# A change to a kernel

A Trainium2 kernel in Tile. Each change is traced through the code before it is run; then its result is given, and at the end why.

## The inputs

From the reference program:

~~~python
kernel_name = 'mk_gps_d1_gnn_r16_1fc262'
~~~

The reference program's inputs, by name, type and shape:

~~~text
x: float32 [3125, 256]
src: int32 [100000]
dst: int32 [100000]
L0_gnn_theta_w: float32 [256, 256]
L0_gnn_theta_b: float32 [256]
L0_gnn_phi_w: float32 [256, 256]
L0_gnn_phi_b: float32 [256]
L0_mix_w_qkv: float32 [1536, 256]
L0_mix_w_out: float32 [256, 512]
L0_mix_b_out: float32 [256]
L0_ffn_Wr: float32 [256, 8]
L0_ffn_br: float32 [8]
L0_ffn_ln_g: float32 [8, 256]
L0_ffn_ln_b: float32 [8, 256]
L0_ffn_W1: float32 [8, 256, 1024]
L0_ffn_b1: float32 [8, 1024]
L0_ffn_W2: float32 [8, 1024, 256]
L0_ffn_b2: float32 [8, 256]
~~~

## The kernel

This version passes the check below. Parts that the changes do not touch are left out, as marked.

~~~python
from contextlib import ExitStack
import concourse.bass as bass
import concourse.tile as tile
from concourse import mybir
from concourse._compat import with_exitstack
from concourse.masks import make_identity
F32 = mybir.dt.float32
BF16 = mybir.dt.bfloat16
I32 = mybir.dt.int32
I16 = mybir.dt.int16
U32 = mybir.dt.uint32
AF = mybir.ActivationFunctionType
OP = mybir.AluOpType
AX = mybir.AxisListType
PSUM = bass.MemoryType.PSUM
DRAM = bass.MemoryType.DRAM
P = 128
N = 3125
NT = 25
NP = NT * P
TAIL = N - (NT - 1) * P
D = 256
NE = 100000
T = 782
EP = P * T
HEADS, DH = 8, 64
INNER = HEADS * DH
E = 8
H = 1024
FC = H // P
SM = 4 + FC
EPS = 1e-5
NEG = -1.0e38
GROUPS = ((12, 25), (6, 12), (1, 6), (0, 1))
STEPS = (240, 161, 228, 153)
CAPS = (512, 256, 256)
G = len(GROUPS)
COL = [sum(STEPS[:g]) for g in range(G + 1)]
W = 8
WN = 4
LAG, CARRIED, PER_MIX = 6, 4, 8
PER_TILE = (4, 5, 4, 6)
TICK = 1.25
ROWS = 256
KEYS = 391
KR = EP // KEYS
DUMP = NP
@with_exitstack
def gps_layer(ctx: ExitStack, tc: tile.TileContext, x, src, dst, thetaT, phiT, gbias, wq, wkvT,
              woT, bout, wr, br, small, w12, b2, out):
    nc = tc.nc
    keep = ctx.enter_context(tc.tile_pool(name="keep", bufs=1))
    dram = ctx.enter_context(tc.tile_pool(name="dram", bufs=1, space=DRAM))
    clock = {"now": 0.0, "edges": 0, "tasks": 0, "pe": 0.0}
    def on_pe(us):
        clock["pe"] = max(clock["pe"], clock["now"]) + us / TICK
    def row_index(ap):
        return bass.IndirectOffsetOnAxis(ap=ap, axis=0)
    issued = []
    ahead = []
    def behind(now):
        for a in now:
            for b in ahead:
                tc.add_manual_dep(a.ins, b.ins.name, mybir.DependencyInfo(
                    mybir.DependencyClass.NoSync, mybir.DependencyReason.DATA), reason="issue order")
        ahead[:] = now
        issued.extend(now)
    def gather(to, table, index):
        got = nc.gpsimd.indirect_dma_start(out=to, out_offset=None, in_=table, in_offset=row_index(index))
        behind([got])
    def scatter(*rows):
        put = []
        for table, index, of in rows:
            put.append(nc.gpsimd.indirect_dma_start(out=table, out_offset=row_index(index), in_=of, in_offset=None))
            for b in put[:-1]:
                tc.declare_no_dep(put[-1].ins, b.ins, reason="distinct rows")
        behind(put)
    b_d = dram.tile([NP, D], F32, name="b_d")
    s_d = dram.tile([EP + 1, D], F32, name="s_d")
    c_d = dram.tile([NP + P, D], F32, name="c_d")
    xs_d = [dram.tile([E * cap + 2 * P * (GROUPS[g][1] - GROUPS[g][0]), D], F32, name=f"xs_d{g}")
            for g, cap in enumerate(CAPS)]
    ys_d = [dram.tile([E * cap + 1, D], F32, name=f"ys_d{g}") for g, cap in enumerate(CAPS)]
    ident = keep.tile([P, P], F32, name="ident")
    make_identity(nc, ident)
    win = ExitStack()
    wide = win.enter_context(tc.tile_pool(name="win", bufs=WN))
    mm = win.enter_context(tc.tile_pool(name="mm", bufs=2, space=PSUM))
    early = ExitStack()
    ea = early.enter_context(tc.tile_pool(name="early", bufs=1))
    apart = ea.tile([P, P], I32, name="apart")
    nc.gpsimd.iota(apart, pattern=[[1, P]], base=0, channel_multiplier=-1)
    before = keep.tile([P, P], F32, name="before")
    nc.vector.tensor_scalar(before, apart, 0.0, None, op0=OP.is_gt)
    def to_next(pool, apart):
        one_more = pool.tile([P, P], F32, name="one_more")
        nc.vector.tensor_scalar(one_more, apart, -1.0, None, op0=OP.is_equal)
        wraps = pool.tile([P, P], F32, name="wraps")
        nc.vector.tensor_scalar(wraps, apart, float(P - 1), None, op0=OP.is_equal)
        return one_more, wraps
    following = to_next(ea, apart)
    one_less = ea.tile([P, P], F32, name="one_less")
    nc.vector.tensor_scalar(one_less, apart, 1.0, None, op0=OP.is_equal)
    wraps_b = ea.tile([P, P], F32, name="wraps_b")
    nc.vector.tensor_scalar(wraps_b, apart, float(1 - P), None, op0=OP.is_equal)
    ones = keep.tile([P, P], F32, name="ones")
    nc.vector.memset(ones, 1.0)
    count = keep.tile([P, E], F32, name="count")
    nc.gpsimd.iota(count, pattern=[[1, E]], base=0, channel_multiplier=0, allow_small_or_imprecise_dtypes=True)
    one_h = keep.tile([P, 1], BF16, name="one_h")
    nc.vector.memset(one_h, 1.0)
    node = keep.tile([P, NT], F32, name="node")
    nc.gpsimd.iota(node, pattern=[[P, NT]], base=0, channel_multiplier=1, allow_small_or_imprecise_dtypes=True)
    lane = node[:, 0:1]
    eps = keep.tile([P, 1], F32, name="eps")
    nc.vector.memset(eps, EPS)
    real = keep.tile([P, 1], F32, name="real")
    nc.vector.tensor_scalar(real, lane, float(TAIL), None, op0=OP.is_lt)
    dstI = ea.tile([P, T], I32, name="dstI")
    srcI = keep.tile([P, T], I32, name="srcI")
    cut = keep.tile([P, T], F32, name="cut")
    x_sb = keep.tile([P, NT, D], F32, name="x_sb")
    SPLIT = GROUPS[0][0]
    xn_lo = keep.tile([P, SPLIT, D], F32, name="xn_lo")
    xn_hi = keep.tile([P, NT - SPLIT, D], F32, name="xn_hi")
    def xn2(i):
        return xn_lo[:, i, :] if i < SPLIT else xn_hi[:, i - SPLIT, :]
    def xnT(i, c=None):
        rows = xn2(i).rearrange("p (c k) -> p c k", c=2)
        return rows if c is None else rows[:, c, :]
    end_i = keep.tile([P, NT], I32, name="end_i")
    carry_i = keep.tile([P, G], I32, name="carry_i")
    through = keep.tile([P, G, P], BF16, name="through")
    am_w = keep.tile([P, 2, 2 * D], F32, name="am_w")
    bias = keep.tile([1, 2 * D], F32, name="bias")
    wr_sb = keep.tile([P, 2, E], F32, name="wr_sb")
    br_sb = keep.tile([1, E], F32, name="br_sb")
    b2_sb = keep.tile([E, D], F32, name="b2_sb")
    sm = keep.tile([P, SM, E], F32, name="sm")
    bad = keep.tile([P, G], F32, name="bad")
    share = keep.tile([P, 2, NT], F32, name="share")
    slot_i = keep.tile([P, 2, NT], I32, name="slot_i")
    from_i = keep.tile([P, 2, NT], I32, name="from_i")
    full = keep.tile([P, E], F32, name="full")
    nc.vector.memset(bad, 0.0)
    def rows_of(of, g):
        return of[P * COL[g]:P * COL[g + 1]].rearrange("(p t) -> p t", t=STEPS[g])
    x_rows = x[0:(NT - 1) * P].rearrange("(i p) d -> p i d", p=P)
    def load_x():
        nc.vector.memset(x_sb[:, NT - 1, :], 0.0)
        for i0 in range(0, NT - 1, 6):
            nc.sync.dma_start(x_sb[:, i0:i0 + 6, :], x_rows[:, i0:i0 + 6, :])
        nc.sync.dma_start(x_sb[0:TAIL, NT - 1, :], x[(NT - 1) * P:N])
    def moments(pool, of, n):
        st = pool.tile([P, nc.vector.BN_STATS_DIM], F32, name=f"st{n}")
        nc.vector.bn_stats(st, of)
        mv = pool.tile([P, nc.vector.BN_AGGR_DIM], F32, name=f"mv{n}")
        nc.vector.bn_aggr(mv, st)
        return mv[:, 0:1], mv[:, 1:2]
    def normalize(to, of, mean, rs):
        nc.vector.tensor_scalar(to, of, mean, rs, op0=OP.subtract, op1=OP.mult)
    def norm_stages(work, ps, i, wb=None, b_rows=None, held=None):
        mean, var = moments(work, x_sb[:, i, :], 0)
        rs = work.tile([P, 1], F32, name="rs")
        nc.scalar.activation(rs, var, AF.Sqrt, bias=eps)
        yield
        nc.vector.reciprocal(rs, rs)
        xn = work.tile([P, D], F32, name="xn")
        normalize(xn, x_sb[:, i, :], mean, rs)
        tr = ps.tile([P, 2, P], F32, name="tr")
        for c in range(2):
            nc.tensor.transpose(tr[:, c, :], xn[:, c * P:(c + 1) * P], ident)
        yield
        nc.scalar.copy(xnT(i), tr)
        yield
        if wb is not None:
            bp = ps.tile([P, D], F32, name="bp")
            for c in range(2):
                nc.tensor.matmul(bp, xnT(i, c), wb[:, c, :], start=(c == 0), stop=(c == 1))
            yield
            if i % 5 == 0:
                held["bt"] = work.tile([P, 5, D], F32, name="bt", bufs=2)
            nc.scalar.copy(held["bt"][:, i % 5, :], bp)
            if i % 5 == 4:
                nc.sync.dma_start(b_rows[:, i - 4:i + 1, :], held["bt"])
    def skewed(pieces, stages, also):
        pieces = list(pieces)
        for k in range(len(pieces) + max(ago for _, ago in stages)):
            for stage, ago in stages:
                if 0 <= k - ago < len(pieces):
                    next(pieces[k - ago], None)
            if k in also:
                also[k]()
    def search(pool, work, ps, flat):
        table = flat.rearrange("(r t) -> r t", t=KEYS)
        ends = work.tile([P, 2], I32, name="ends")
        with nc.allow_non_contiguous_dma(reason="one edge of each run"):
            for k in range(2):
                nc.sync.dma_start(ends[:, k:k + 1], table[k * P:(k + 1) * P, KEYS - 1:KEYS])
        ends_f = work.tile([P, 2], F32, name="ends_f")
        nc.vector.tensor_copy(ends_f, ends)
        row = work.tile([P, NP], I16, name="row")
        nc.gpsimd.iota(row, pattern=[[1, NP]], base=0, channel_multiplier=0)
        past_p = ps.tile([P, NT, 2], F32, name="past_p")
        for k in range(2):
            past = work.tile([P, NP], BF16, name="past")
            nc.vector.tensor_scalar(past, row, ends_f[:, k:k + 1], None, op0=OP.is_le)
            for i in range(NT):
                nc.tensor.matmul(past_p[:, i, k:k + 1], past[:, i * P:(i + 1) * P], one_h, start=True, stop=True)
        run = pool.tile([P, NT], F32, name="run")
        nc.vector.tensor_reduce(run, past_p, AX.X, OP.add)
        keys = {}
        def fetch():
            run_i = pool.tile([P, NT], I32, name="run_i")
            nc.vector.tensor_copy(run_i, run)
            for i in reversed(range(NT)):
                keys[i] = pool.tile([P, KEYS], I32, name=f"keys{i}")
                gather(keys[i], table, run_i[:, i:i + 1])
        return run, keys, fetch
    def places(pool, ps, run, keys, bound, following):
        upto = pool.tile([P, NT + 1], F32, name="upto")
        nc.vector.memset(upto[:, NT:NT + 1], 0.0)
        for i in reversed(range(NT)):
            hit = pool.tile([P, KEYS], BF16, name="hit", bufs=2)
            nc.vector.tensor_scalar(hit, keys[i], node[:, i:i + 1], 0.0, op0=OP.is_ge, op1=OP.add,
                                    accum_out=upto[:, i:i + 1])
            yield 2
        nc.vector.scalar_tensor_tensor(upto[:, 0:NT], run, float(KEYS), upto[:, 0:NT], op0=OP.mult, op1=OP.add)
        next_p = ps.tile([P, NT], F32, name="mm")
        nc.tensor.matmul(next_p, following[0], upto[:, 0:NT], start=True, stop=False)
        nc.tensor.matmul(next_p, following[1], upto[:, 1:NT + 1], start=False, stop=True)
        yield 2
        has = pool.tile([P, NT], F32, name="has")
        nc.vector.tensor_tensor(has, upto[:, 0:NT], next_p, OP.is_gt)
        nc.vector.tensor_tensor(has, has, upto[:, 0:NT], OP.mult)
        for (i0, i1), most in bound:
            nc.vector.tensor_scalar(end_i[:, i0:i1], has[:, i0:i1], float(most), None, op0=OP.min)
    def borders(pool, ps, firsts, lasts, ok, following):
        n = len(firsts)
        fl = pool.tile([P, 2, n + 1], F32, name="fl")
# ... lines 241 to 245 left out
        next_p = ps.tile([P, n], F32, name="mm")
# ... lines 247 to 249 left out
        to = pool.tile([P, n], F32, name="to")
        nc.vector.tensor_tensor(to, fl[:, 1, 0:n], next_p, OP.not_equal)
        nc.vector.tensor_scalar(to, to, ok, None, op0=OP.mult)
        valid = pool.tile([P, n], F32, name="valid")
        nc.vector.tensor_scalar(valid, fl[:, 1, 0:n], 0.0, None, op0=OP.is_ge)
        nc.vector.tensor_tensor(to, to, valid, OP.mult)
        dump = pool.tile([P, 1], F32, name="dump")
# ... lines 257 to 260 left out
        new = pool.tile([P, P], F32, name="new")
        rows = pool.tile([P, 2, P], F32, name="rows")
        for g in range(n):
            rows_p = ps.tile([P, 2, P], F32, name="mm")
# ... lines 265 to 271 left out
            rows = pool.tile([P, 2, P], F32, name="rows")
# ... lines 273 to 276 left out
            nc.vector.tensor_scalar(through[:, g, :], through[:, g, :], NEG, None, op0=OP.mult)
    def cuts(dstI, lo, hi):
        nc.vector.tensor_tensor(cut[:, lo + 1:hi], dstI[:, lo + 1:hi], dstI[:, lo:hi - 1], OP.not_equal)
        nc.vector.tensor_scalar(cut[:, lo + 1:hi], cut[:, lo + 1:hi], NEG, None, op0=OP.mult)
    def fold(g, j, t, last):
        if last is not None:
            nc.vector.scalar_tensor_tensor(g[:, j, :], last, cut[:, t:t + 1], g[:, j, :], op0=OP.add, op1=OP.max)
        return g[:, j, :]
    def carry(pool, ps, g, last, chain):
        lt_p = ps.tile([P, 2, P], F32, name="mm")
# ... lines 287 to 290 left out
        st = pool.tile([P, 2, P], F32, name="ct", bufs=2)
        for c in range(2):
            nc.vector.tensor_tensor_scan(st[:, c, :], through[:, g, :], lt_p[:, c, :],
                                         chain[0][:, c, P - 1:P] if chain else 0.0, op0=OP.add, op1=OP.max)
        chain[:] = [st]
        yield 2
        cr_p = ps.tile([P, D], F32, name="mm")
# ... lines 298 to 301 left out
        cr = pool.tile([P, D], F32, name="cr", bufs=1)
        nc.vector.tensor_copy(cr, cr_p)
        yield 3
        scatter((c_d[:], carry_i[:, g:g + 1], cr))
    def last_rows(work, i, table):
        r1 = work.tile([P, D], F32, name="r1", bufs=4)
        gather(r1, table, end_i[:, i:i + 1])
        return r1
    def carried_rows(work, i, n):
        r2 = work.tile([P, 3, D], F32, name="r2")
        nc.sync.dma_start(r2[:, 0:n, :], c_d[i * P:(i + n) * P, :].rearrange("(i p) d -> p i d", p=P))
        return r2
    def token_tile(work, ps, i, r1, r2, top, top_i):
        xi = x_sb[:, i, :]
        yield 2
        am = ps.tile([P, 2 * D], F32, name="am")
        nc.tensor.matmul(am, ones[0:1, :], bias, start=True, stop=False)
        for c in range(2):
            nc.tensor.matmul(am, xnT(i, c), am_w[:, c, :], start=False, stop=False)
        nc.tensor.matmul(am[:, D:2 * D], ident, xi, start=False, stop=True)
        on_pe(3.1)
        yield 3
        give = work.tile([P, 2 * D], F32, name="give")
        nc.scalar.copy(give, am)
        yield 5
        nc.vector.tensor_max(r1, r1, r2)
        nc.vector.tensor_add(r1, r1, give[:, 0:D])
        yield 1
        nc.vector.scalar_tensor_tensor(xi, r1, 0.0, give[:, D:2 * D], op0=OP.max, op1=OP.add)
        yield 1
        mean, var = moments(work, xi, 1)
        rs = work.tile([P, 2], F32, name="rs1")
        nc.vector.tensor_scalar(rs[:, 0:1], var, EPS, None, op0=OP.add)
        nc.vector.reciprocal(rs[:, 1:2], rs[:, 0:1])
        nc.vector.tensor_scalar(rs[:, 1:2], rs[:, 1:2], var, EPS, op0=OP.mult, op1=OP.add)
        nc.scalar.activation(rs, rs, AF.Sqrt)
        yield 4
        nc.vector.reciprocal(rs, rs)
        off = work.tile([P, 1], F32, name="off")
        nc.vector.scalar_tensor_tensor(off, mean, -1.0, rs[:, 0:1], op0=OP.mult, op1=OP.mult)
        xt = work.tile([P, D], F32, name="xt")
        nc.scalar.activation(xt, xi, AF.Identity, bias=off, scale=rs[:, 0:1])
        nc.scalar.activation(xn2(i), xt, AF.Copy, scale=rs[:, 1:2])
        yield 3
        tr = ps.tile([P, 2, P], F32, name="mm")
        for c in range(2):
            nc.tensor.transpose(tr[:, c, :], xt[:, c * P:(c + 1) * P], ident)
        on_pe(0.6)
        yield 3
        xtT = work.tile([P, 2, P], F32, name="xtT")
        nc.scalar.copy(xtT, tr)
        yield 2
        lg = ps.tile([P, E], F32, name="mm")
        nc.tensor.matmul(lg, ones[0:1, :], br_sb, start=True, stop=False)
        for c in range(2):
            nc.tensor.matmul(lg, xtT[:, c, :], wr_sb[:, c, :], start=False, stop=(c == 1))
        on_pe(0.5)
        yield 6
        nc.vector.max(top, lg)
        nc.vector.max_index(top_i, top, lg)
    def shares(ro, i0, i1, top, top_i, made):
        nt = i1 - i0
# ... lines 364 to 370 left out
        which = ro.tile([P, nt, 2], F32, name="which")
        nc.vector.tensor_copy(which, top_i[:, :, 0:2])
        yield 1
        pick = ro.tile([P, 2, nt, E], F32, name="pick")
# ... lines 375 to 378 left out
    def slots(ro, ps, g, pick):
        (i0, i1), cap = GROUPS[g], CAPS[g]
        nt = i1 - i0
        took = ro.tile([P, nt, E], F32, name="took")
# ... lines 383 to 385 left out
        cnt_p = ps.tile([P, 2, nt, E], F32, name="mm")
# ... lines 387 to 389 left out
        tot = ro.tile([P, E, nt], F32, name="tot")
        nc.vector.tensor_copy(tot, cnt_p[:, 1].rearrange("p i e -> p e i"))
        upto = ro.tile([P, E, nt], F32, name="upto_e")
# ... lines 393 to 396 left out
        rank = ro.tile([P, nt, E], F32, name="rank")
        nc.vector.tensor_tensor(rank, cnt_p[:, 0], upto.rearrange("p e i -> p i e"), OP.add)
        over = ro.tile([P, nt, E], F32, name="over")
        nc.vector.tensor_scalar(over, rank, float(cap), None, op0=OP.is_ge)
        lost = ro.tile([P, nt, E], F32, name="lost")
        nc.vector.tensor_tensor(lost, over, took, OP.mult)
        nc.vector.tensor_reduce(bad[:, 1 + g:2 + g], lost.rearrange("p i e -> p (i e)"), AX.X, OP.add)
        yield 1
        base = ro.tile([P, E], F32, name="base")
        nc.vector.tensor_scalar(base, count, float(cap), None, op0=OP.mult)
        nc.vector.tensor_tensor(rank, rank, base[:, None, :].to_broadcast([P, nt, E]), OP.add)
        dump = ro.tile([P, nt], F32, name="dump2")
        nc.vector.tensor_scalar(dump, node[:, i0:i1], float(E * cap - i0 * P), None, op0=OP.add)
        away = ro.tile([P, nt, E], F32, name="away")
        nc.vector.tensor_tensor(away, dump[:, :, None].to_broadcast([P, nt, E]), rank, OP.subtract)
        nc.vector.tensor_tensor(away, away, over, OP.mult)
        nc.vector.tensor_tensor(rank, rank, away, OP.add)
        yield 1
        mine = ro.tile([P, 2, nt, E], F32, name="mine")
        nc.vector.tensor_tensor(mine, pick, rank[:, None, :, :].to_broadcast([P, 2, nt, E]), OP.mult)
        slot_f = ro.tile([P, 2, nt], F32, name="slot_f")
        nc.vector.tensor_reduce(slot_f, mine, AX.X, OP.add)
        nc.vector.tensor_scalar(from_i[:, :, i0:i1], slot_f, float(E * cap), None, op0=OP.min)
        out2 = ro.tile([P, nt], F32, name="out2")
        nc.vector.tensor_scalar(out2, slot_f[:, 1, :], float(E * cap), float(nt * P), op0=OP.is_ge, op1=OP.mult)
        nc.vector.tensor_tensor(slot_f[:, 1, :], slot_f[:, 1, :], out2, OP.add)
        nc.vector.tensor_copy(slot_i[:, :, i0:i1], slot_f)
    def rows_in(i):
        return P if i < NT - 1 else TAIL
    HALF = FC * D
    def first_of(w):
        return w.rearrange("p (c f k) -> p c f k", c=2, f=FC)
    def second_of(w):
        return w.rearrange("p (f d) -> p f d", f=FC)
    def load_w(pool, e, queue):
        w = pool.tile([P, 2 * HALF], F32, name="w")
        queue.dma_start(w, w12[e])
        return first_of(w[:, 0:HALF]), second_of(w[:, HALF:2 * HALF])
    class Units:
        def __init__(self, ps, act, n, whole=False):
            self.ps, self.act, self.n, self.behind, self.whole = ps, act, n, None, whole
        def run(self, e, w1t, xe, w2t, done, between):
            n = self.n
            hT = []
            for f in range(FC):
                hp = self.ps.tile([P, ROWS], F32, name="hp")
                for c in range(2):
                    nc.tensor.matmul(hp[:, 0:n], w1t[:, c, f, :], xe[:, c, 0:n], start=(c == 0), stop=(c == 1))
                hT.append(self.act.tile([P, ROWS], F32, name="hT", bufs=14))
                nc.scalar.activation(hT[f][:, 0:n], hp[:, 0:n], AF.Gelu, bias=sm[:, 4 + f, e:e + 1])
                on_pe(n / P * 0.46)
                self.second(f)
# ... lines 449 to 453 left out
        def second(self, f):
# ... lines 455 to 463 left out
            for k in range(f * per, (f + 1) * per):
                r, q = k // FC, k % FC
                if q == 0:
                    yp[r] = self.ps.tile([P, D], F32, name="yp")
# ... lines 468 to 470 left out
        def last(self):
            for f in range(FC + 1):
                self.second(f)
                yield
    def room(least=0.25):
        return max(least, clock["pe"] - clock["now"] - 2)
    class Stream:
        def __init__(self, wts, act, ps):
            self.wts, self.act, self.ps = wts, act, ps
            self.lots, self.through, self.open = [], set(), True
            self.held = {}
        def add(self, g):
            self.lots += [(g, e, h) for e in range(E) for h in range(CAPS[g] // ROWS)]
        def two(self, what, v):
            g, e, h = self.lots[2 * v]
            one = CAPS[g] == 2 * ROWS
            rows = what[g][e * CAPS[g]:e * CAPS[g] + 2 * ROWS]
            return rows.rearrange("(k p s) d -> p k s d", p=P, k=1 if one else 2)
        def at(self, to):
            return xn_hi[:, 4 * to:4 * to + 4, :]
        def as_two(self, rows, v):
            return rows.rearrange("p (k s) d -> p k s d", k=1 if CAPS[self.lots[2 * v][0]] == 2 * ROWS else 2)
        def rows(self, v):
            if 2 * v < len(self.lots) and ("xs", v) not in self.held:
                xs = self.held["xs", v] = self.at(v % 2)
                nc.scalar.dma_start(self.as_two(xs, v), self.two(xs_d, v))
        def turn(self, u):
            if ("xs", u // 2) in self.held and ("tr", u) not in self.held:
                tr = self.held["tr", u] = self.ps.tile([P, 2, ROWS], F32, name="trf", bufs=1)
                for c in range(2):
                    for r in range(ROWS // P):
                        nc.tensor.transpose(tr[:, c, r * P:(r + 1) * P],
                                            self.held["xs", u // 2][:, u % 2 * 2 + r, c * P:(c + 1) * P], ident)
                on_pe(ROWS / P * 0.6)
        def scaled(self, u):
            if ("tr", u) in self.held and ("xe", u) not in self.held:
                e = self.lots[u][1]
                xe = self.held["xe", u] = self.act.tile([P, 2, ROWS], F32, name="xe")
                for c in range(2):
                    nc.scalar.activation(xe[:, c, :], self.held["tr", u][:, c, :], AF.Identity,
                                         bias=sm[:, 2 + c, e:e + 1], scale=sm[:, c, e:e + 1])
        def next_w(self, q):
            self.held["w", q] = load_w(self.wts, q % E, nc.scalar)
        def go(self):
            units = Units(self.ps, self.act, ROWS)
# ... lines 516 to 518 left out
            while True:
                if u == len(self.lots):
# ... lines 521 to 525 left out
                    while u == len(self.lots):
                        yield 1
                if ("xe", u) not in self.held:
                    self.rows(u // 2)
                    yield 8
                    self.turn(u)
# ... lines 532 to 536 left out
                if u % 2 == 0:
                    ys = self.at(2) if v % 2 else self.act.tile([P, 4, D], F32, name="ys", bufs=1)
                def done(r, yp, u=u, ys=ys):
                    g, e, h = self.lots[u]
                    nc.tensor.matmul(yp, ident[0:E, e:e + 1].to_broadcast([E, P]), b2_sb, start=False, stop=True)
                    nc.scalar.copy(ys[:, u % 2 * 2 + r, :], yp)
                    if u % 2 and r:
                        nc.scalar.dma_start(self.two(ys_d, u // 2), self.as_two(ys, u // 2))
                        if u + 1 == len(self.lots) or self.lots[u + 1][0] != g:
                            self.through.add(g)
                between = {4: lambda: self.turn(u + 1), 6: lambda: self.scaled(u + 1)}
                if u % 2 == 0:
                    between[1] = lambda: self.rows(v + 1)
                if h == 0:
                    q += 1
                    if q:
                        between[7] = lambda: self.next_w(q + 2)
                w1t, w2t = self.held["w", q]
                for _ in units.run(e, w1t, self.held["xe", u], w2t, done, between):
                    yield room()
                u += 1
            self.next_w(q + 3)
            for e in range(3):
                dense_w[e] = self.held["w", q + 1 + e]
    def dense_tile(act, ps, mm, i, pick, w, next_w):
        by = act.tile([P, 2, E], F32, name="by", bufs=1)
# ... lines 563 to 565 left out
        tr = mm.tile([P, 2, P], F32, name="mm")
        for c in range(2):
            nc.tensor.transpose(tr[:, c, :], xn2(i)[:, c * P:(c + 1) * P], ident)
        xT = act.tile([P, 2, P], F32, name="xT", bufs=1)
        nc.vector.tensor_copy(xT, tr)
        held = {}
        yield 1
        def scaled(e):
            if e < E:
                held["xe", e] = act.tile([P, 2, ROWS], F32, name="xe")
                for c in range(2):
                    nc.vector.tensor_scalar(held["xe", e][:, c, 0:P], xT[:, c, :], sm[:, c, e:e + 1],
                                            sm[:, 2 + c, e:e + 1], op0=OP.mult, op1=OP.add)
        scaled(0)
        o = act.tile([P, D], F32, name="o", bufs=1)
        def second_bias():
            bt_p = mm.tile([E, P], F32, name="mm")
            nc.tensor.transpose(bt_p, full, ident)
            bt = act.tile([E, P], F32, name="bt", bufs=1)
            nc.vector.tensor_copy(bt, bt_p)
            held["bt"] = bt
        def add_bias():
            bb = mm.tile([P, D], F32, name="mm")
            nc.tensor.matmul(bb, held["bt"], b2_sb, start=True, stop=True)
            nc.vector.tensor_add(o, x_sb[:, i, :], bb)
        units = Units(ps, act, P, True)
        for e in range(E):
            def done(r, yp, e=e):
                nc.vector.scalar_tensor_tensor(o, yp, full[:, e:e + 1], o, op0=OP.mult, op1=OP.add)
# ... lines 595 to 597 left out
            if e:
                between[7] = lambda e=e: next_w(e - 1)
            for _ in units.run(e, w[e][0], held["xe", e], w[e][1], done, between):
                yield 1
        for _ in units.last():
            yield 1
        n = rows_in(i)
        nc.sync.dma_start(out[i * P:i * P + n, :], o[0:n])
    def all_of(steps):
        for _ in steps:
            pass
    ET = mybir.EngineType
# ... lines 610 to 612 left out
    work = first.enter_context(tc.tile_pool(name="first", bufs=3))
    once = first.enter_context(tc.tile_pool(name="once", bufs=1))
    ps1 = first.enter_context(tc.tile_pool(name="first_p", bufs=2, space=PSUM))
    ps0 = first.enter_context(tc.tile_pool(name="past_p", bufs=1, space=PSUM))
    wb = once.tile([P, 2, D], F32, name="wb")
    nc.scalar.dma_start(am_w[:, :, 0:D], thetaT.rearrange("(c p) o -> p c o", p=P))
    nc.scalar.dma_start(wb, phiT.rearrange("(c p) o -> p c o", p=P))
    run, keys, run_keys = search(ea, once, ps0, dst)
    load_x()
    nc.vector.tensor_sub(wb, wb, am_w[:, :, 0:D])
    for g in range(G):
        nc.sync.dma_start(srcI[:, COL[g]:COL[g + 1]], rows_of(src, g))
        nc.sync.dma_start(dstI[:, COL[g]:COL[g + 1]], rows_of(dst, g))
    b_rows = b_d.rearrange("(i p) d -> p i d", p=P)
    b_held = {}
    skewed((norm_stages(work, ps1, i, wb, b_rows, b_held) for i in range(NT)), ((4, 5), (3, 4), (2, 3), (1, 2), (0, 0)), {8: run_keys})
    first.close()
    ea = early.enter_context(tc.tile_pool(name="early2", bufs=1))
    wkv = ea.tile([P, 2, 2 * INNER], F32, name="wkv")
    nc.scalar.dma_start(wkv, wkvT.rearrange("(c p) e -> p c e", p=P))
    mixp = early.enter_context(tc.tile_pool(name="mix", bufs=2))
    p1 = early.enter_context(tc.tile_pool(name="p1", bufs=1, space=PSUM))
    p2 = early.enter_context(tc.tile_pool(name="p2", bufs=2, space=PSUM))
    wq_sb = ea.tile([P, INNER // P, D], F32, name="wq_sb")
    wo_sb = ea.tile([P, INNER // P, D], F32, name="wo_sb")
    ok = ea.tile([P, 1], F32, name="ok")
    c_rows = c_d[0:NP].rearrange("(p t) d -> p t d", p=P)
    cuts(dstI, 0, STEPS[0])
    def loads():
        am_b = ea.tile([1, 3 * D], F32, name="am_b")
        nc.scalar.dma_start(am_b[:, 0:D], bout)
        nc.scalar.dma_start(am_b[:, D:3 * D], gbias)
        nc.scalar.dma_start(wr_sb, wr.rearrange("(c p) e -> p c e", p=P))
        nc.scalar.dma_start(br_sb, br)
        nc.scalar.dma_start(b2_sb, b2)
        nc.scalar.dma_start(sm, small)
        low = ea.tile([P, 1, D], F32, name="low")
        nc.vector.memset(low, NEG)
        zero = ea.tile([P, 1, D], F32, name="zero")
        nc.vector.memset(zero, 0.0)
        yield 20
        nc.vector.tensor_add(bias[:, 0:D], am_b[:, D:2 * D], am_b[:, 2 * D:3 * D])
        nc.vector.tensor_copy(bias[:, D:2 * D], am_b[:, 0:D])
        nc.scalar.dma_start(wq_sb, wq.rearrange("(r p) d -> p r d", p=P))
        nc.scalar.dma_start(wo_sb, woT.rearrange("(r p) o -> p r o", p=P))
        yield 10
        nc.scalar.dma_start(s_d[0:1, :], low[0:1, 0, :])
        nc.scalar.dma_start(c_rows, low.to_broadcast([P, NT, D]))
        for g, cap in enumerate(CAPS):
            nc.scalar.dma_start(ys_d[g][E * cap:E * cap + 1, :], zero[0:1, 0, :])
            fill = xs_d[g][0:E * cap].rearrange("(e p t) d -> e p t d", p=P, e=E)
            for e in range(E):
                yield 6
                nc.scalar.dma_start(fill[e], zero.to_broadcast([P, cap // P, D]))
    def order():
        for g in range(1, G):
            cuts(dstI, COL[g], COL[g + 1])
            yield 1
        fl = ea.tile([P, 2, G + 1], F32, name="fl")
        for g in range(G):
            nc.vector.tensor_copy(fl[:, 0, g:g + 1], dstI[:, COL[g]:COL[g] + 1])
            nc.vector.tensor_copy(fl[:, 1, g + 1:g + 2], dstI[:, COL[g + 1] - 1:COL[g + 1]])
        nc.vector.memset(fl[:, 1, 0:1], float(N))
        yield 1
        prev_p = mm.tile([P, G], F32, name="mm")
        nc.tensor.matmul(prev_p, one_less, fl[:, 1, 1:G + 1], start=True, stop=False)
        nc.tensor.matmul(prev_p, wraps_b, fl[:, 1, 0:G], start=False, stop=True)
        rises = ea.tile([P, T - 1], BF16, name="rises")
        nc.vector.tensor_tensor(rises, dstI[:, 1:T], dstI[:, 0:T - 1], OP.is_gt)
        yield 1
        nc.vector.tensor_reduce(bad[:, 0:1], rises, AX.X, OP.add)
        yield 1
        flag = ea.tile([P, 2 * G], F32, name="flag")
        nc.vector.memset(flag[:, G:G + 1], 0.0)
        nc.vector.tensor_tensor(flag[:, 0:G], fl[:, 0, 0:G], prev_p, OP.is_gt)
        for g in range(1, G):
            nc.vector.tensor_scalar(flag[:, G + g:G + g + 1], fl[:, 0, g:g + 1], float(GROUPS[g - 1][0] * P), None,
                                    op0=OP.is_ge)
        rise = ea.tile([P, 1], F32, name="rise")
        nc.vector.tensor_reduce(rise, flag, AX.X, OP.add)
        nc.vector.tensor_add(bad[:, 0:1], bad[:, 0:1], rise)
        yield 1
        all_p = mm.tile([P, 1], F32, name="mm")
        nc.tensor.matmul(all_p, ones, bad[:, 0:1], start=True, stop=True)
        yield 2
        nc.vector.tensor_scalar(ok, all_p, 0.0, None, op0=OP.is_equal)
        yield 1
        firsts = [dstI[:, COL[g]:COL[g] + 1] for g in range(G)]
        lasts = [dstI[:, COL[g + 1] - 1:COL[g + 1]] for g in range(G)]
        yield from borders(ea, mm, firsts, lasts, ok, following)
        yield from places(ea, mm, run, keys, [(GROUPS[g], P * COL[g + 1]) for g in range(G)], following)
    dots_p = p1.tile([P, 4, P], F32, name="dots_p")
    def mixer_weights():
        wm = ea.tile([P, 2 * 2 * HEADS], F32, name="wm")
        wkv_h = wkv.rearrange("p c (h e) -> p (c h) e", e=DH)
        nc.vector.tensor_reduce(wm, wkv_h, AX.X, OP.add)
        nc.vector.tensor_scalar(wm, wm, 1.0 / DH, None, op0=OP.mult)
        nc.vector.tensor_tensor(wkv_h, wkv_h, wm[:, :, None].to_broadcast([P, 4 * HEADS, DH]), OP.subtract)
    def mixer(i):
        kv = p2.tile([P, 2, INNER], F32, name="kv")
# ... lines 713 to 717 left out
        sq = mixp.tile([P, 2 * HEADS, DH], F32, name="sq")
        nc.scalar.activation(sq, kv.rearrange("p k (h e) -> p (k h) e", e=DH), AF.Square)
        vn = mixp.tile([P, INNER], F32, name="vn")
        nc.scalar.copy(vn, kv[:, 1, :])
        yield 3
        var = mixp.tile([P, 2 * HEADS], F32, name="var")
        nc.vector.tensor_reduce(var, sq, AX.X, OP.add)
        yield 2
        rs = mixp.tile([P, 2 * HEADS], F32, name="rsk")
# ... lines 727 to 729 left out
        both = mixp.tile([P, HEADS], F32, name="both")
        nc.vector.tensor_mul(both, rs[:, 0:HEADS], rs[:, HEADS:2 * HEADS])
        kn = mixp.tile([P, HEADS, DH], F32, name="kn")
# ... lines 733 to 739 left out
    def mixer_product():
        yield 6
        dt = ea.tile([P, 4, P], F32, name="dt")
# ... lines 743 to 747 left out
        gs = ea.tile([P, 4, D], F32, name="gs")
        for r in range(4):
            gp = mm.tile([P, D], F32, name="mm")
# ... lines 751 to 753 left out
        for c in range(2):
            mp = mm.tile([P, D], F32, name="mm")
# ... lines 756 to 760 left out
    def start(task, at=None):
        clock["tasks"] += 1
        tasks.append([clock["now"] if at is None else at, clock["tasks"], task])
# ... lines 764 to 779 left out
    def open_late():
        early.close()
        for name, n in (("tok", 2), ("route", 1), ("wts", 3), ("act", 2), ("end", 2)):
            at_hand[name] = late.enter_context(tc.tile_pool(name=name, bufs=n))
        at_hand["ffp"] = late.enter_context(tc.tile_pool(name="ffp", bufs=2, space=PSUM))
        at_hand["amp"] = late.enter_context(tc.tile_pool(name="amp", bufs=1, space=PSUM))
        at_hand["ffn"] = Stream(at_hand["wts"], at_hand["act"], at_hand["ffp"])
        start(at_hand["ffn"].go())
    class Both:
        def tile(self, shape, dt, name):
            return (at_hand["amp"] if name == "am" else mm).tile(shape, dt, name=name)
    both_ps = Both()
    def all_done(some):
        return not any(t[2] is one for t in tasks for one in some)
    def group(g):
        i0, i1 = GROUPS[g]
        ro = at_hand["route"]
        top = ro.tile([P, i1 - i0, E], F32, name="top")
        top_i = ro.tile([P, i1 - i0, E], U32, name="top_i")
        tok = at_hand["tok"]
        table = s_d[0:1 + P * COL[g + 1], :]
# ... lines 801 to 831 left out
        put = []
        for i in range(i0, i1):
            n = rows_in(i)
            for k in range(2):
                put.append((xs_d[g][:], slot_i[0:n, k, i:i + 1], xn2(i)[0:n]))
        scatter(*put)
        yield 6
# ... lines 839 to 852 left out
    def into_windows(e):
        halves = []
        for k in range(2):
            half = wide.tile([P, HALF], F32, name="g")
            nc.sync.dma_start(half, w12[e, :, k * HALF:(k + 1) * HALF])
            halves.append(half)
        dense_w[e] = first_of(halves[0]), second_of(halves[1])
    def next_dense(e):
        if e < 3:
            dense_w[e + 5] = load_w(at_hand["wts"], e + 5, nc.sync)
    def combine(g, i, nt):
        n = rows_in(i)
        y = [at_hand["end"].tile([P, 2, D], F32, name=f"y{k}") for k in range(2)]
        for t in range(nt):
            for k in range(2):
                gather(y[k][0:n, t, :], ys_d[g][:], from_i[0:n, k, i + t:i + t + 1])
            yield 1
        yield 6
        for t in range(nt):
            for k, also in enumerate((x_sb[0:n, i + t, :], y[0][0:n, t, :])):
                nc.vector.scalar_tensor_tensor(y[k][0:n, t, :], y[k][0:n, t, :], share[0:n, k, i + t:i + t + 1], also,
                                               op0=OP.mult, op1=OP.add)
            yield 1
        rows = out[i * P:i * P + n] if nt == 1 else out[i * P:(i + nt) * P].rearrange("(t p) d -> p t d", p=P)
        nc.sync.dma_start(rows, y[1][0:n, 0, :] if nt == 1 else y[1])
    def combines(g):
        i0, i1 = GROUPS[g]
        whole = i1 - (i1 == NT)
        for i in range(i0, whole, 2):
            start(combine(g, i, min(2, whole - i)))
            yield 8
        if i1 == NT:
            start(combine(g, NT - 1, 1))
    def starts(g):
        n = -(-STEPS[g] // W)
        at = [STEPS[g] * k // n for k in range(n + 1)]
        return [(a, b - a) for a, b in zip(at, at[1:])]
    def folding():
        for g in range(G):
            last = None
            rows = s_d[1 + P * COL[g]:1 + P * COL[g + 1], :].rearrange("(p t) d -> p t d", t=STEPS[g])
            for w, (t0, n) in enumerate(starts(g)):
                for j in range(n):
                    while clock["edges"] < COL[g] + t0 + j + LAG and clock["edges"] < T + LAG:
                        yield 1
                    last = fold(wins[g, w], j, COL[g] + t0 + j, last)
                nc.sync.dma_start(rows[:, t0:t0 + n, :], wins[g, w][:, 0:n, :])
            clock["last"] = last
            if g == 0:
                open_late()
            start(group(g))
    wins = {}
    start(folding())
    start(loads(), 1)
    start(order(), 8)
    def mixers():
        yield 4
        mixer_weights()
        yield 6
        for i in range(NT):
            start(mixer(i))
            yield PER_MIX
        yield 12
        yield from mixer_product()
    start(mixers())
    for g in range(G):
        for w, (t0, n) in enumerate(starts(g)):
            wins[g, w] = wide.tile([P, W, D], F32, name="g")
            for j in range(n):
                t = COL[g] + t0 + j
                gather(wins[g, w][:, j, :], b_d[:], srcI[:, t:t + 1])
                clock["now"] += 1
                clock["edges"] += 1
                tick()
    while tasks:
        clock["now"] += 1
        clock["edges"] += 1
        tick()
    sum_p = mm.tile([1, G], F32, name="mm")
    nc.tensor.matmul(sum_p, ones[:, 0:1], bad, start=True, stop=True)
    odd_f = keep.tile([1, 1], F32, name="odd_f")
    nc.vector.tensor_reduce(odd_f, sum_p, AX.X, OP.add)
    odd = keep.tile([1, 1], I32, name="odd")
# ... lines 936 to 940 left out
    del ahead[:]
    with tc.If(wrong > 0), tc.tile_pool(name="general", bufs=1) as ge:
        flat_d = dram.tile([EP], I32, name="flat_d")
        dstI = ge.tile([P, T], I32, name="dstI")
        with tc.tile_pool(name="sort", bufs=1) as so, tc.tile_pool(name="sort_w", bufs=2) as sw, \
                tc.tile_pool(name="sort_p", bufs=1, space=PSUM) as ps:
            LOW = 64
            rec = so.tile([P, T, 2], I32, name="rec")
            raw = so.tile([P, T], I32, name="raw")
            nc.sync.dma_start(raw, dst.rearrange("(p t) -> p t", p=P))
            nc.vector.tensor_scalar(rec[:, :, 0], raw, -1.0, float(N - 1), op0=OP.mult, op1=OP.add)
            raw = so.tile([P, T], I32, name="raw")
            nc.sync.dma_start(raw, src.rearrange("(p t) -> p t", p=P))
            nc.vector.tensor_copy(rec[:, :, 1], raw)
            digit = so.tile([P, T], I32, name="digit")
            key = so.tile([P, T], F32, name="key")
            all1 = so.tile([P, T], F32, name="all1")
            nc.vector.memset(all1, 1.0)
            pos = so.tile([P, T], F32, name="pos")
            posI = so.tile([P, T], I32, name="posI")
            num = so.tile([P, LOW], F32, name="num")
            for step in range(2):
                if step == 0:
                    nc.vector.tensor_scalar(digit, rec[:, :, 0], LOW - 1, None, op0=OP.bitwise_and)
                    kinds = LOW
                else:
                    nc.vector.tensor_scalar(digit, rec[:, :, 0], 6, None, op0=OP.logical_shift_right)
                    kinds = NP // LOW
                nc.vector.tensor_copy(key, digit)
                for v in range(kinds):
                    eq = sw.tile([P, T], F32, name="eq")
                    nc.vector.tensor_scalar(eq, key, float(v), None, op0=OP.is_equal)
                    nc.vector.tensor_reduce(num[:, v:v + 1], eq, AX.X, OP.add)
                pre_p = ps.tile([P, LOW], F32, name="pre_p")
                nc.tensor.matmul(pre_p[:, 0:kinds], before, num[:, 0:kinds], start=True, stop=True)
                tot_p = ps.tile([P, LOW], F32, name="tot_p")
                nc.tensor.matmul(tot_p[:, 0:kinds], ones, num[:, 0:kinds], start=True, stop=True)
                tot = sw.tile([P, LOW], F32, name="tot")
                nc.vector.tensor_copy(tot[:, 0:kinds], tot_p[:, 0:kinds])
                base = sw.tile([P, LOW], F32, name="base")
# ... lines 981 to 986 left out
                for v in range(kinds):
                    eq = sw.tile([P, T], F32, name="eq")
                    nc.vector.tensor_scalar(eq, key, float(v), None, op0=OP.is_equal)
                    run_ = sw.tile([P, T], F32, name="run")
# ... lines 991 to 994 left out
                rec_d = dram.tile([EP, 2], I32, name=f"rec_d{step}")
# ... lines 996 to 1002 left out
        with tc.tile_pool(name="again", bufs=1) as ag, tc.tile_pool(name="again_w", bufs=2) as aw, \
                tc.tile_pool(name="again_mm", bufs=2, space=PSUM) as ps, \
                tc.tile_pool(name="again_p", bufs=1, space=PSUM) as ps1:
            run, keys, run_keys = search(ag, ag, ps1, flat_d)
            run_keys()
            apart = ag.tile([P, P], I32, name="apart")
# ... lines 1009 to 1011 left out
            yes = ag.tile([P, 1], F32, name="yes")
# ... lines 1013 to 1015 left out
            low = ag.tile([P, 1, D], F32, name="low")
# ... lines 1017 to 1022 left out
            for t0 in range(0, T, W):
                n = min(W, T - t0)
                g = aw.tile([P, W, D], F32, name="g")
# ... lines 1026 to 1031 left out
        with tc.tile_pool(name="all", bufs=2) as al, tc.tile_pool(name="all_w", bufs=2) as aw, \
                tc.tile_pool(name="all_p", bufs=2, space=PSUM) as ps, \
                tc.tile_pool(name="all_mm", bufs=1, space=PSUM) as pm:
            for i in range(NT):
                top = al.tile([P, 1, E], F32, name="top")
                top_i = al.tile([P, 1, E], U32, name="top_i")
# ... lines 1038 to 1042 left out
                def next_w(e):
                    if e + 2 < E:
                        w[e + 2] = load_w(aw, e + 2, nc.sync)
# ... lines 1046 to 1048 left out
def kernel(x, src, dst, L0_gnn_theta_w, L0_gnn_theta_b, L0_gnn_phi_w, L0_gnn_phi_b, L0_mix_w_qkv,
# ... lines 1050 to 1056 left out
    fill = np.zeros(EP - NE, np.int32)
    small = np.concatenate([a(L0_ffn_ln_g).reshape(E, 2, P), a(L0_ffn_ln_b).reshape(E, 2, P),
                            a(L0_ffn_b1).reshape(E, FC, P)], axis=1).transpose(2, 1, 0)
# ... lines 1060 to 1079 left out
    args = [nc.dram_tensor(k, v.shape, mybir.dt.from_np(v.dtype), kind="ExternalInput").ap()
            for k, v in arrays.items()]
    args.append(nc.dram_tensor("out", (N, D), F32, kind="ExternalOutput").ap())
# ... lines 1083 to 1086 left out
~~~

## The check

Each version is built for the chip and then run in the instruction-level simulator with its race detector on. The run must end, and the outputs must be finite and agree with the reference within bounds. A version can fail by a data race, a semaphore race, a deadlock, NaN or inf, wrong values, a read of memory that it has not written, or a refusal by the build. The simulator fills memory that was never written with NaN and refuses most reads of bytes that still belong to an earlier tile. Tile gives a tile its slot at its first write; tiles of one tag take their slots in the order in which the code first writes them, while other ready work may be reordered; a deadlock over slots is found when the kernel is built.

## Change 1, to the kernel above

~~~diff
--- before.py
+++ after.py
@@ -65,6 +65,13 @@
                     mybir.DependencyClass.NoSync, mybir.DependencyReason.DATA), reason="issue order")
         ahead[:] = now
         issued.extend(now)
+    moved = []
+    def move(queue, to, of):
+        now = queue.dma_start(to, of)
+        if moved:
+            tc.add_manual_dep(now.ins, moved[-1].ins.name, mybir.DependencyInfo(
+                mybir.DependencyClass.NoSync, mybir.DependencyReason.DATA), reason="issue order")
+        moved[:] = [now]
     def gather(to, table, index):
         got = nc.gpsimd.indirect_dma_start(out=to, out_offset=None, in_=table, in_offset=row_index(index))
         behind([got])
@@ -149,8 +156,8 @@
     def load_x():
         nc.vector.memset(x_sb[:, NT - 1, :], 0.0)
         for i0 in range(0, NT - 1, 6):
-            nc.sync.dma_start(x_sb[:, i0:i0 + 6, :], x_rows[:, i0:i0 + 6, :])
-        nc.sync.dma_start(x_sb[0:TAIL, NT - 1, :], x[(NT - 1) * P:N])
+            move(nc.sync, x_sb[:, i0:i0 + 6, :], x_rows[:, i0:i0 + 6, :])
+        move(nc.sync, x_sb[0:TAIL, NT - 1, :], x[(NT - 1) * P:N])
     def moments(pool, of, n):
         st = pool.tile([P, nc.vector.BN_STATS_DIM], F32, name=f"st{n}")
         nc.vector.bn_stats(st, of)
@@ -182,7 +189,7 @@
                 held["bt"] = work.tile([P, 5, D], F32, name="bt", bufs=2)
             nc.scalar.copy(held["bt"][:, i % 5, :], bp)
             if i % 5 == 4:
-                nc.sync.dma_start(b_rows[:, i - 4:i + 1, :], held["bt"])
+                move(nc.sync, b_rows[:, i - 4:i + 1, :], held["bt"])
     def skewed(pieces, stages, also):
         pieces = list(pieces)
         for k in range(len(pieces) + max(ago for _, ago in stages)):
@@ -196,7 +203,7 @@
         ends = work.tile([P, 2], I32, name="ends")
         with nc.allow_non_contiguous_dma(reason="one edge of each run"):
             for k in range(2):
-                nc.sync.dma_start(ends[:, k:k + 1], table[k * P:(k + 1) * P, KEYS - 1:KEYS])
+                move(nc.sync, ends[:, k:k + 1], table[k * P:(k + 1) * P, KEYS - 1:KEYS])
         ends_f = work.tile([P, 2], F32, name="ends_f")
         nc.vector.tensor_copy(ends_f, ends)
         row = work.tile([P, NP], I16, name="row")
@@ -309,7 +316,7 @@
         return r1
     def carried_rows(work, i, n):
         r2 = work.tile([P, 3, D], F32, name="r2")
-        nc.sync.dma_start(r2[:, 0:n, :], c_d[i * P:(i + n) * P, :].rearrange("(i p) d -> p i d", p=P))
+        move(nc.sync, r2[:, 0:n, :], c_d[i * P:(i + n) * P, :].rearrange("(i p) d -> p i d", p=P))
         return r2
     def token_tile(work, ps, i, r1, r2, top, top_i):
         xi = x_sb[:, i, :]
@@ -430,7 +437,7 @@
         return w.rearrange("p (f d) -> p f d", f=FC)
     def load_w(pool, e, queue):
         w = pool.tile([P, 2 * HALF], F32, name="w")
-        queue.dma_start(w, w12[e])
+        move(queue, w, w12[e])
         return first_of(w[:, 0:HALF]), second_of(w[:, HALF:2 * HALF])
     class Units:
         def __init__(self, ps, act, n, whole=False):
@@ -493,7 +500,7 @@
         def rows(self, v):
             if 2 * v < len(self.lots) and ("xs", v) not in self.held:
                 xs = self.held["xs", v] = self.at(v % 2)
-                nc.scalar.dma_start(self.as_two(xs, v), self.two(xs_d, v))
+                move(nc.scalar, self.as_two(xs, v), self.two(xs_d, v))
         def turn(self, u):
             if ("xs", u // 2) in self.held and ("tr", u) not in self.held:
                 tr = self.held["tr", u] = self.ps.tile([P, 2, ROWS], F32, name="trf", bufs=1)
@@ -541,7 +548,7 @@
                     nc.tensor.matmul(yp, ident[0:E, e:e + 1].to_broadcast([E, P]), b2_sb, start=False, stop=True)
                     nc.scalar.copy(ys[:, u % 2 * 2 + r, :], yp)
                     if u % 2 and r:
-                        nc.scalar.dma_start(self.two(ys_d, u // 2), self.as_two(ys, u // 2))
+                        move(nc.scalar, self.two(ys_d, u // 2), self.as_two(ys, u // 2))
                         if u + 1 == len(self.lots) or self.lots[u + 1][0] != g:
                             self.through.add(g)
                 between = {4: lambda: self.turn(u + 1), 6: lambda: self.scaled(u + 1)}
@@ -602,7 +609,7 @@
         for _ in units.last():
             yield 1
         n = rows_in(i)
-        nc.sync.dma_start(out[i * P:i * P + n, :], o[0:n])
+        move(nc.sync, out[i * P:i * P + n, :], o[0:n])
     def all_of(steps):
         for _ in steps:
             pass
@@ -615,21 +622,21 @@
     ps1 = first.enter_context(tc.tile_pool(name="first_p", bufs=2, space=PSUM))
     ps0 = first.enter_context(tc.tile_pool(name="past_p", bufs=1, space=PSUM))
     wb = once.tile([P, 2, D], F32, name="wb")
-    nc.scalar.dma_start(am_w[:, :, 0:D], thetaT.rearrange("(c p) o -> p c o", p=P))
-    nc.scalar.dma_start(wb, phiT.rearrange("(c p) o -> p c o", p=P))
+    move(nc.scalar, am_w[:, :, 0:D], thetaT.rearrange("(c p) o -> p c o", p=P))
+    move(nc.scalar, wb, phiT.rearrange("(c p) o -> p c o", p=P))
     run, keys, run_keys = search(ea, once, ps0, dst)
     load_x()
     nc.vector.tensor_sub(wb, wb, am_w[:, :, 0:D])
     for g in range(G):
-        nc.sync.dma_start(srcI[:, COL[g]:COL[g + 1]], rows_of(src, g))
-        nc.sync.dma_start(dstI[:, COL[g]:COL[g + 1]], rows_of(dst, g))
+        move(nc.sync, srcI[:, COL[g]:COL[g + 1]], rows_of(src, g))
+        move(nc.sync, dstI[:, COL[g]:COL[g + 1]], rows_of(dst, g))
     b_rows = b_d.rearrange("(i p) d -> p i d", p=P)
     b_held = {}
     skewed((norm_stages(work, ps1, i, wb, b_rows, b_held) for i in range(NT)), ((4, 5), (3, 4), (2, 3), (1, 2), (0, 0)), {8: run_keys})
     first.close()
     ea = early.enter_context(tc.tile_pool(name="early2", bufs=1))
     wkv = ea.tile([P, 2, 2 * INNER], F32, name="wkv")
-    nc.scalar.dma_start(wkv, wkvT.rearrange("(c p) e -> p c e", p=P))
+    move(nc.scalar, wkv, wkvT.rearrange("(c p) e -> p c e", p=P))
     mixp = early.enter_context(tc.tile_pool(name="mix", bufs=2))
     p1 = early.enter_context(tc.tile_pool(name="p1", bufs=1, space=PSUM))
     p2 = early.enter_context(tc.tile_pool(name="p2", bufs=2, space=PSUM))
@@ -640,12 +647,12 @@
     cuts(dstI, 0, STEPS[0])
     def loads():
         am_b = ea.tile([1, 3 * D], F32, name="am_b")
-        nc.scalar.dma_start(am_b[:, 0:D], bout)
-        nc.scalar.dma_start(am_b[:, D:3 * D], gbias)
-        nc.scalar.dma_start(wr_sb, wr.rearrange("(c p) e -> p c e", p=P))
-        nc.scalar.dma_start(br_sb, br)
-        nc.scalar.dma_start(b2_sb, b2)
-        nc.scalar.dma_start(sm, small)
+        move(nc.scalar, am_b[:, 0:D], bout)
+        move(nc.scalar, am_b[:, D:3 * D], gbias)
+        move(nc.scalar, wr_sb, wr.rearrange("(c p) e -> p c e", p=P))
+        move(nc.scalar, br_sb, br)
+        move(nc.scalar, b2_sb, b2)
+        move(nc.scalar, sm, small)
         low = ea.tile([P, 1, D], F32, name="low")
         nc.vector.memset(low, NEG)
         zero = ea.tile([P, 1, D], F32, name="zero")
@@ -653,17 +660,17 @@
         yield 20
         nc.vector.tensor_add(bias[:, 0:D], am_b[:, D:2 * D], am_b[:, 2 * D:3 * D])
         nc.vector.tensor_copy(bias[:, D:2 * D], am_b[:, 0:D])
-        nc.scalar.dma_start(wq_sb, wq.rearrange("(r p) d -> p r d", p=P))
-        nc.scalar.dma_start(wo_sb, woT.rearrange("(r p) o -> p r o", p=P))
+        move(nc.scalar, wq_sb, wq.rearrange("(r p) d -> p r d", p=P))
+        move(nc.scalar, wo_sb, woT.rearrange("(r p) o -> p r o", p=P))
         yield 10
-        nc.scalar.dma_start(s_d[0:1, :], low[0:1, 0, :])
-        nc.scalar.dma_start(c_rows, low.to_broadcast([P, NT, D]))
+        move(nc.scalar, s_d[0:1, :], low[0:1, 0, :])
+        move(nc.scalar, c_rows, low.to_broadcast([P, NT, D]))
         for g, cap in enumerate(CAPS):
-            nc.scalar.dma_start(ys_d[g][E * cap:E * cap + 1, :], zero[0:1, 0, :])
+            move(nc.scalar, ys_d[g][E * cap:E * cap + 1, :], zero[0:1, 0, :])
             fill = xs_d[g][0:E * cap].rearrange("(e p t) d -> e p t d", p=P, e=E)
             for e in range(E):
                 yield 6
-                nc.scalar.dma_start(fill[e], zero.to_broadcast([P, cap // P, D]))
+                move(nc.scalar, fill[e], zero.to_broadcast([P, cap // P, D]))
     def order():
         for g in range(1, G):
             cuts(dstI, COL[g], COL[g + 1])
@@ -854,7 +861,7 @@
         halves = []
         for k in range(2):
             half = wide.tile([P, HALF], F32, name="g")
-            nc.sync.dma_start(half, w12[e, :, k * HALF:(k + 1) * HALF])
+            move(nc.sync, half, w12[e, :, k * HALF:(k + 1) * HALF])
             halves.append(half)
         dense_w[e] = first_of(halves[0]), second_of(halves[1])
     def next_dense(e):
@@ -874,7 +881,7 @@
                                                op0=OP.mult, op1=OP.add)
             yield 1
         rows = out[i * P:i * P + n] if nt == 1 else out[i * P:(i + nt) * P].rearrange("(t p) d -> p t d", p=P)
-        nc.sync.dma_start(rows, y[1][0:n, 0, :] if nt == 1 else y[1])
+        move(nc.sync, rows, y[1][0:n, 0, :] if nt == 1 else y[1])
     def combines(g):
         i0, i1 = GROUPS[g]
         whole = i1 - (i1 == NT)
@@ -896,7 +903,7 @@
                     while clock["edges"] < COL[g] + t0 + j + LAG and clock["edges"] < T + LAG:
                         yield 1
                     last = fold(wins[g, w], j, COL[g] + t0 + j, last)
-                nc.sync.dma_start(rows[:, t0:t0 + n, :], wins[g, w][:, 0:n, :])
+                move(nc.sync, rows[:, t0:t0 + n, :], wins[g, w][:, 0:n, :])
             clock["last"] = last
             if g == 0:
                 open_late()
@@ -938,7 +945,7 @@
     late.close()
     win.close()
     wrong = nc.values_load(odd[0:1, 0:1])
-    del ahead[:]
+    del ahead[:], moved[:]
     with tc.If(wrong > 0), tc.tile_pool(name="general", bufs=1) as ge:
         flat_d = dram.tile([EP], I32, name="flat_d")
         dstI = ge.tile([P, T], I32, name="dstI")
~~~

### Trace

1. Hunks in order.
- Helper: new list `moved` and `move(queue, to, of)`. It issues the DMA and adds a NoSync edge from it to the previous `move`.
- `load_x`: six-tile loads and the tail load of `x_sb`.
- `norm_stages`: the store of `bt` (2 slots) to `b_d`.
- `search`: two loads into `ends`.
- `carried_rows`: load of `r2` (tag `r2`, pool `tok`, 2 slots).
- `load_w`: tag `w`, on the given queue (3 slots in `wts`).
- `Stream.rows` loads part of `xn_hi`; `done` stores `ys` to `ys_d`.
- `dense_tile`: store of `o`.
- Start: `am_w`, `wb`, `srcI`, `dstI`, `wkv`; then all of `loads()`.
- `into_windows` (tag `g`, 4 slots), `combine` store, `folding` window store.
- `del ahead[:], moved[:]` before the `If`.
No shape, address, slot count or engine changes.

2. Edge direction. `behind` calls `tc.add_manual_dep(a.ins, b.ins.name, ...)`, with `a` new and `b` old. `move` passes `now.ins` and `moved[-1].ins.name`, so again the new instruction depends on the old one. For the first call `moved` is empty and no edge is made. For the second (`wb`) the edge goes to the `am_w` load. The chain runs in code order, and closes no cycle by itself.

3. Operands. Each `move(q, to, of)` keeps destination and source in the order of the replaced call, including `move(queue, w, w12[e])` and the conditional source in `combine`. Queues remain SP or ACT, both legal for a plain copy; no line moves a DMA to PSUM or adds a cast. `move` is defined before `load_x`, `search` and every other user, and `now` is local, so no `clock["now"]` is touched.

4. Does NoSync lose a wait that data needs? The edge is added beside the tracked accesses. The Trainium skill says that two DMAs are not ordered by queue and that a dependent one must wait for the completion semaphore, so adjacent moves with a true overlap would be the worrying case. The `ends` pair writes columns 0 and 1. The `s_d[0:1]` and `c_rows` pair only shares the read of `low`. The `c_d` fill and `carried_rows` are separated by the `ys_d` and `xs_d` fills. The two halves in `into_windows` are distinct tiles. No adjacent printed pair needs the new edge for its data, and no dependency is declared absent.

5. Can the chain close a slot cycle? This needs move X before move Y in the code, X waiting for a slot whose last reader comes after X, and that reader depending on Y. Data edges alone go forward, so only early first writes matter. The gather chain of `behind` must be included, since a gather can wait for a store and a store for a gather.

6. Tag `g`, four slots, by hand. Group 0 has 240 steps, so n = 30 windows of 8. Window 0 takes edges 0..7; `fold` of edge 7 waits for `clock["edges"]` to reach 7 + LAG = 13, and then its store is written. Window 4's first gather is edge 32, about 18 edges later in code. A middle window, 15, ends at edge 127, and its store is near 133; window 19 starts at 152. The last window of group 3 (153 steps, 20 windows) is folded because the loop after the edges goes on advancing `edges`. So the store that frees a slot precedes the gather that needs it. Every move before that store is earlier than the gather too, so by data edges alone none can wait for that gather or a later one. This closes for the windows; `tick` is left out, but the printed counters set these distances.

7. Tag `w`, three slots, in the stream. At expert q, f = 7 calls `next_w(q + 2)`, which takes the slot of q - 1. For q = 1 this is w3 in w0's slot. The remaining readers of w0 are the second-half matmuls of the previous unit, run by `self.second(f)` during this unit. Part of `second` is left out. If one reader lies after the load, it needs `hT`, a `yp` slot and the ACT copy into `ys`. Does that need a later DMA? The previous use of the same `ys` buffer is pair v - 2; its store is written while unit 2v - 2 runs, well before. No later move is needed.

8. `rows(v + 1)` is written at unit 2v, f = 1, into `at((v + 1) % 2)`. The old content is pair v - 1, whose second half is turned at unit 2v - 2, f = 4. The new load waits only for earlier transposes and the scatter of that group. That scatter waits for earlier gathers, whose windows step 6 frees by stores earlier still. Closed.

9. `r2`, two slots, is the tight one: `group` is partly left out, so the exact call spacing is unseen. A tile's use, `nc.vector.tensor_max(r1, r1, r2)`, comes 10 yield units after the tile starts. If the load two batches on were written slightly before that use, it would wait for the `tensor_max`. That operation needs its `r1` gather and its `r2`. `r1` and `r2` are passed in, so both DMAs come before the tile's first yield; only a load written more than 10 units before the use could precede them. The printed lines show no such inversion.

10. `combine`: two gather yields, 6, then two more, so its store is written about 10 units after its start. Starts are 8 apart and `y0`, `y1` have two slots. Combine c + 2 starts at 16, after c's store at 10. The store itself waits only for its own gathers, which are earlier. Closed.

11. The pool change. `open_late` runs after group 0's folding, near edge 246, and `wts` may take memory of `early`. The fills in `loads` take 1 + 20 + 10 + 24 * 6 = 175 units. The mixers start their last tile near 4 + 6 + 24 * 8 = 202, and the product starts at 222. The first `w` load may wait for them, and later window stores wait behind it. They use earlier DMAs only, so this is delay and no cycle.

12. `dense_tile` and `into_windows`. After the stream, `next_w(q + 3)` takes w q's slot, giving dense experts 0, 1, 2. `into_windows` takes `g` slots; its call site is left out. `next_dense` loads e + 5 after expert e, at f = 7 of e + 1. Matmul readers of the old weights need no later load.

13. The `If`. Would the first move inside it depend on an instruction outside the block? `del ahead[:], moved[:]` empties the list just before entry, so no edge crosses. Inside, moves chain among themselves; two-slot `w` loads follow dense experts in order. Closed.

14. Weighing. The riskiest new effect is the cross-queue chain meeting slot waits, with `r2` and `w` next to window stores. The stores that free slots are written before the gathers that need them, and no printed reader needs a later move. Data and addresses are unchanged, and tracked waits remain. The forecast is a pass, with deadlock as the residual risk because `group` and `tick` are partly unseen.

Verdict before the run: it passes the check (chance of passing: 77 in 100).

### Result

The version passed the check. It also gave the right result on a Trainium2 chip.

## Why change 1 passed

A near version produced NaN or inf:

~~~text
NonfiniteError: xs_d0_63 has 30464 nan elements, 23.2421875%
~~~

From that version to this one (the hunks that bear on the fault; 13 others are left out):

~~~diff
--- before.py
+++ after.py
@@ -66,4 +66,11 @@
         ahead[:] = now
         issued.extend(now)
+    moved = []
+    def move(queue, to, of):
+        now = queue.dma_start(to, of)
+        if moved:
+            tc.add_manual_dep(now.ins, moved[-1].ins.name, mybir.DependencyInfo(
+                mybir.DependencyClass.NoSync, mybir.DependencyReason.DATA), reason="issue order")
+        moved[:] = [now]
     def gather(to, table, index):
         got = nc.gpsimd.indirect_dma_start(out=to, out_offset=None, in_=table, in_offset=row_index(index))
@@ -494,5 +501,5 @@
             if 2 * v < len(self.lots) and ("xs", v) not in self.held:
                 xs = self.held["xs", v] = self.at(v % 2)
-                nc.scalar.dma_start(self.as_two(xs, v), self.two(xs_d, v))
+                move(nc.scalar, self.as_two(xs, v), self.two(xs_d, v))
         def turn(self, u):
             if ("xs", u // 2) in self.held and ("tr", u) not in self.held:
@@ -654,11 +661,15 @@
         nc.vector.tensor_add(bias[:, 0:D], am_b[:, D:2 * D], am_b[:, 2 * D:3 * D])
         nc.vector.tensor_copy(bias[:, D:2 * D], am_b[:, 0:D])
-        nc.scalar.dma_start(wq_sb, wq.rearrange("(r p) d -> p r d", p=P))
-        nc.scalar.dma_start(wo_sb, woT.rearrange("(r p) o -> p r o", p=P))
+        move(nc.scalar, wq_sb, wq.rearrange("(r p) d -> p r d", p=P))
+        move(nc.scalar, wo_sb, woT.rearrange("(r p) o -> p r o", p=P))
         yield 10
-        nc.scalar.dma_start(s_d[0:1, :], low[0:1, 0, :])
-        nc.scalar.dma_start(c_rows, low.to_broadcast([P, NT, D]))
+        move(nc.scalar, s_d[0:1, :], low[0:1, 0, :])
+        move(nc.scalar, c_rows, low.to_broadcast([P, NT, D]))
         for g, cap in enumerate(CAPS):
-            nc.scalar.dma_start(ys_d[g][E * cap:E * cap + 1, :], zero[0:1, 0, :])
+            move(nc.scalar, ys_d[g][E * cap:E * cap + 1, :], zero[0:1, 0, :])
+            fill = xs_d[g][0:E * cap].rearrange("(e p t) d -> e p t d", p=P, e=E)
+            for e in range(E):
+                yield 6
+                move(nc.scalar, fill[e], zero.to_broadcast([P, cap // P, D]))
     def order():
         for g in range(1, G):
@@ -893,5 +904,5 @@
                         yield 1
                     last = fold(wins[g, w], j, COL[g] + t0 + j, last)
-                nc.sync.dma_start(rows[:, t0:t0 + n, :], wins[g, w][:, 0:n, :])
+                move(nc.sync, rows[:, t0:t0 + n, :], wins[g, w][:, 0:n, :])
             clock["last"] = last
             if g == 0:
~~~

The change could break most easily where the chain of `move` edges, across both queues, meets a slot wait. The printed counters keep it forward: `fold` waits for `COL[g] + t0 + j + LAG`, so window 0's store is written near edge 13, before window 4's gather of edge 32 needs the slot; each new edge points to an earlier move.

The other thing to keep is the zero fill. `move(nc.scalar, fill[e], zero.to_broadcast([P, cap // P, D]))` still writes every one of the `E * cap` expert rows. Group 0 has 12·128 + 53 = 1589 tokens, so at most 3178 of 4096 rows are scattered, and at least 918 have no other writer.

The near version lacks exactly that fill loop, along with `move`. Its message counts 30464 NaN in `xs_d0_63`: 119 rows of 256, out of 131072 elements, which is one `[P, 4, D]` read of 512 rows. The reader is likely the load in `Stream.rows`; the message names only the tensor. The rule comes from the check's statement: memory never written holds NaN. The near run shows the fill's need; it tests nothing about the chain, since it has no `move`.

The trace in hindsight. Step 6 decided it, with step 2. Step 3's kept operand order also covers the fills, yet no step says why the rows need them.

Step 4's "no dependency is declared absent" holds for the moves; `scatter` does call `tc.declare_no_dep`, but only between scatters. Step 8 is false in "waits only for earlier transposes and the scatter of that group": the load also reads rows that only the `fill[e]` stores write.

The counts 18 ("about"), 133, 152, 175, 202, 222 and 10 agree with the code. Steps 6, 7, 9, 11 and 12 rested partly on left-out lines (`second`, `group`, `tick`, the `between` dict); the pass settles the doubt about a slot deadlock.

To carry over. When DMAs are rerouted through a helper that chains their issue order, check that every slot-freeing store precedes the gather that needs the slot, and that each fill of DRAM rows read whole but scattered only in part is still issued.
